# Issue order of the tensor engine's slot in the attention output phase: running moments, output projection and row maxima

A Trainium2 kernel in raw Bass, reviewed for correctness before it was run.

## The reference

~~~python
import numpy as np
import jax
import jax.numpy as jnp
def _softmax(x, axis=-1):
    return jax.nn.softmax(x, axis=axis)
def _gelu(x):
    return jax.nn.gelu(x, approximate=True)
def _silu(x):
    return jax.nn.silu(x)
def _sigmoid(x):
    return jax.nn.sigmoid(x)
def _layernorm(x, axis=-1, eps=1e-5):
    m = jnp.mean(x, axis=axis, keepdims=True)
    v = jnp.var(x, axis=axis, keepdims=True)
    return (x - m) / jnp.sqrt(v + eps)
def _scatter_add(tgt, idx, src, axis=0):
    return tgt.at[idx].add(src)
def _segment_sum(src, seg, n):
    return jax.ops.segment_sum(src, seg, n)
kernel_name = 'mk_conv_attn_hybrid_d2_conv_nhwc128_0202dc'
def setup_inputs(seed: int = 0):
    np.random.seed(seed)
    _w = jnp.asarray
    def _rec_inputs():
        import jax
        import jax.numpy as jnp
        _gk = jax.random.key(seed)
        x = 7.22e-05 + 1 * jax.random.normal(jax.random.fold_in(_gk, 1), (16, 64, 64, 128), jnp.float32)
        return x
    x = _rec_inputs()
    def _L0_conv_setup():
        import jax, jax.numpy as jnp
        import numpy as np
        B, D0, D1, F, U = (16, 64, 64, 128, 128)
        key = jax.random.key(seed)
        ks = jax.random.split(key, 11)
        std = 0.05
        x = jax.random.normal(ks[0], (B, D0, D1, F), jnp.float32)
        def gen(k):
            kw, ku = jax.random.split(k)
            w = jax.random.normal(kw, (F, U), jnp.float32) * std
            u = jax.random.normal(ku, (U, U), jnp.float32) * std
            b = jnp.zeros((U,), jnp.float32)
            return (w, u, b)
        wf0, uf0, bf0 = gen(ks[1])
        wf1, uf1, bf1 = gen(ks[2])
        wi, ui, bi = gen(ks[3])
        wo, uo, bo = gen(ks[4])
        wc, uc, bc = gen(ks[5])
        return dict(x=x, wf0=wf0, uf0=uf0, bf0=bf0, wf1=wf1, uf1=uf1, bf1=bf1, wi=wi, ui=ui, bi=bi, wo=wo, uo=uo, bo=bo, wc=wc, uc=uc, bc=bc)
    _L0_conv_all = _L0_conv_setup()
    _L0_conv_in = {k: v for k, v in _L0_conv_all.items() if k in ('wf0', 'uf0', 'bf0', 'wf1', 'uf1', 'bf1', 'wi', 'ui', 'bi', 'wo', 'uo', 'bo', 'wc', 'uc', 'bc', )}
    del _L0_conv_all
    def _L1_attn_setup():
        import jax, jax.numpy as jnp
        import numpy as np
        HEADS = 8
        DIM = 128
        DIM_HEAD = 16
        LANDMARKS = 64
        PINV_ITERS = 6
        KS = 33
        LN_EPS = 1e-05
        def moore_penrose_pinv(x, iters=PINV_ITERS):
            abs_x = jnp.abs(x)
            col = abs_x.sum(axis=-1).max()
            row = abs_x.sum(axis=-2).max()
            z = jnp.swapaxes(x, -1, -2) / (col * row)
            I = jnp.eye(x.shape[-1], dtype=x.dtype)
            for _ in range(iters):
                xz = x @ z
                z = 0.25 * z @ (13.0 * I - xz @ (15.0 * I - xz @ (7.0 * I - xz)))
            return z
        key = jax.random.key(seed)
        ks = jax.random.split(key, 4)
        b, n, d = (8, 8192, DIM)
        x = jax.random.normal(ks[0], (b, n, d), dtype=jnp.float32)
        gamma = jnp.ones((d,), jnp.float32)
        beta = jnp.zeros((d,), jnp.float32)
        w_qkv = jax.random.normal(ks[1], (d, 3 * HEADS * DIM_HEAD), jnp.float32) * d ** (-0.5)
        w_out = jax.random.normal(ks[2], (HEADS * DIM_HEAD, d), jnp.float32) * (HEADS * DIM_HEAD) ** (-0.5)
        b_out = jnp.zeros((d,), jnp.float32)
        conv_w = jax.random.normal(ks[3], (HEADS, 1, KS, 1), jnp.float32) * KS ** (-0.5)
        return {'x': x, 'gamma': gamma, 'beta': beta, 'w_qkv': w_qkv, 'w_out': w_out, 'b_out': b_out, 'conv_w': conv_w}
    _L1_attn_all = _L1_attn_setup()
    _L1_attn_in = {k: v for k, v in _L1_attn_all.items() if k in ('gamma', 'beta', 'w_qkv', 'w_out', 'b_out', 'conv_w', )}
    del _L1_attn_all
    def _L1_ffn_setup():
        import jax, jax.numpy as jnp
        import numpy as np
        BN_EPS = 1e-05
        key = jax.random.key(seed)
        k1, k2, k3 = jax.random.split(key, 3)
        B, T, I, H = (64, 2048, 128, 128)
        x = jax.random.normal(k1, (B, T, I), dtype=jnp.float32)
        W = jax.random.normal(k2, (H, I), dtype=jnp.float32) * (1.0 / np.sqrt(I))
        V = jnp.linalg.qr(jax.random.normal(k3, (H, H), dtype=jnp.float32))[0]
        gamma = jnp.ones((H,), dtype=jnp.float32)
        beta = jnp.zeros((H,), dtype=jnp.float32)
        return {'x': x, 'W': W, 'V': V, 'gamma': gamma, 'beta': beta}
    _L1_ffn_all = _L1_ffn_setup()
    _L1_ffn_in = {k: v for k, v in _L1_ffn_all.items() if k in ('W', 'V', 'gamma', 'beta', )}
    del _L1_ffn_all
    return {
        "x": x,
        "L0_conv_wf0": _L0_conv_in["wf0"],
        "L0_conv_uf0": _L0_conv_in["uf0"],
        "L0_conv_bf0": _L0_conv_in["bf0"],
        "L0_conv_wf1": _L0_conv_in["wf1"],
        "L0_conv_uf1": _L0_conv_in["uf1"],
        "L0_conv_bf1": _L0_conv_in["bf1"],
        "L0_conv_wi": _L0_conv_in["wi"],
        "L0_conv_ui": _L0_conv_in["ui"],
        "L0_conv_bi": _L0_conv_in["bi"],
        "L0_conv_wo": _L0_conv_in["wo"],
        "L0_conv_uo": _L0_conv_in["uo"],
        "L0_conv_bo": _L0_conv_in["bo"],
        "L0_conv_wc": _L0_conv_in["wc"],
        "L0_conv_uc": _L0_conv_in["uc"],
        "L0_conv_bc": _L0_conv_in["bc"],
        "L1_attn_gamma": _L1_attn_in["gamma"],
        "L1_attn_beta": _L1_attn_in["beta"],
        "L1_attn_w_qkv": _L1_attn_in["w_qkv"],
        "L1_attn_w_out": _L1_attn_in["w_out"],
        "L1_attn_b_out": _L1_attn_in["b_out"],
        "L1_attn_conv_w": _L1_attn_in["conv_w"],
        "L1_ffn_W": _L1_ffn_in["W"],
        "L1_ffn_V": _L1_ffn_in["V"],
        "L1_ffn_gamma": _L1_ffn_in["gamma"],
        "L1_ffn_beta": _L1_ffn_in["beta"],
    }
def reference(x, L0_conv_wf0, L0_conv_uf0, L0_conv_bf0, L0_conv_wf1, L0_conv_uf1, L0_conv_bf1, L0_conv_wi, L0_conv_ui, L0_conv_bi, L0_conv_wo, L0_conv_uo, L0_conv_bo, L0_conv_wc, L0_conv_uc, L0_conv_bc, L1_attn_gamma, L1_attn_beta, L1_attn_w_qkv, L1_attn_w_out, L1_attn_b_out, L1_attn_conv_w, L1_ffn_W, L1_ffn_V, L1_ffn_gamma, L1_ffn_beta):
    import jax
    import jax.numpy as jnp
    def _L0_conv_ref(x, wf0, uf0, bf0, wf1, uf1, bf1, wi, ui, bi, wo, uo, bo, wc, uc, bc):
        import jax, jax.numpy as jnp
        import numpy as np
        B, D0, D1, F, U = (16, 64, 64, 128, 128)
        b, d0, d1, _ = x.shape
        u_dim = uf0.shape[0]
        def proj(w, bias):
            return jnp.einsum('bijf,fu->ijbu', x, w) + bias
        xf0, xf1, xi, xo, xc = (proj(wf0, bf0), proj(wf1, bf1), proj(wi, bi), proj(wo, bo), proj(wc, bc))
        def col_step(carry, cols):
            h_l, c_l = carry
            pf0, pf1, pi, po, pc, h_u, c_u = cols
            f0 = jax.nn.sigmoid(pf0 + h_u @ uf0)
            f1 = jax.nn.sigmoid(pf1 + h_l @ uf1)
            hsum = h_u + h_l
            it = jax.nn.sigmoid(pi + hsum @ ui)
            ot = jax.nn.sigmoid(po + hsum @ uo)
            cp = jnp.tanh(pc + hsum @ uc)
            c = f0 * c_u + f1 * c_l + it * cp
            h = ot * jnp.tanh(c)
            return ((h, c), (h, c))
        def row_step(carry, xs):
            h_up, c_up = carry
            rf0, rf1, ri, ro, rc = xs
            init = (jnp.zeros((b, u_dim), x.dtype), jnp.zeros((b, u_dim), x.dtype))
            _, (h_row, c_row) = jax.lax.scan(col_step, init, (rf0, rf1, ri, ro, rc, h_up, c_up))
            return ((h_row, c_row), h_row)
        init = (jnp.zeros((d1, b, u_dim), x.dtype), jnp.zeros((d1, b, u_dim), x.dtype))
        _, h_all = jax.lax.scan(row_step, init, (xf0, xf1, xi, xo, xc))
        return jnp.transpose(h_all, (2, 0, 1, 3))
    def _L1_attn_ref(x, gamma, beta, w_qkv, w_out, b_out, conv_w):
        import jax, jax.numpy as jnp
        import numpy as np
        HEADS = 8
        DIM = 128
        DIM_HEAD = 16
        LANDMARKS = 64
        PINV_ITERS = 6
        KS = 33
        LN_EPS = 1e-05
        def moore_penrose_pinv(x, iters=PINV_ITERS):
            abs_x = jnp.abs(x)
            col = abs_x.sum(axis=-1).max()
            row = abs_x.sum(axis=-2).max()
            z = jnp.swapaxes(x, -1, -2) / (col * row)
            I = jnp.eye(x.shape[-1], dtype=x.dtype)
            for _ in range(iters):
                xz = x @ z
                z = 0.25 * z @ (13.0 * I - xz @ (15.0 * I - xz @ (7.0 * I - xz)))
            return z
        b, n, d = x.shape
        h, m, dh = (HEADS, LANDMARKS, DIM_HEAD)
        mu = x.mean(-1, keepdims=True)
        var = ((x - mu) ** 2).mean(-1, keepdims=True)
        xn = (x - mu) * jax.lax.rsqrt(var + LN_EPS) * gamma + beta
        qkv = xn @ w_qkv
        q, k, v = jnp.split(qkv, 3, axis=-1)
        to_heads = lambda t: t.reshape(b, n, h, dh).transpose(0, 2, 1, 3)
        q, k, v = (to_heads(q), to_heads(k), to_heads(v))
        q = q * dh ** (-0.5)
        l = n // m
        q_l = q.reshape(b, h, m, l, dh).mean(axis=3)
        k_l = k.reshape(b, h, m, l, dh).mean(axis=3)
        sim1 = jnp.einsum('bhid,bhjd->bhij', q, k_l)
        sim2 = jnp.einsum('bhid,bhjd->bhij', q_l, k_l)
        sim3 = jnp.einsum('bhid,bhjd->bhij', q_l, k)
        attn1 = jax.nn.softmax(sim1, axis=-1)
        attn2 = jax.nn.softmax(sim2, axis=-1)
        attn3 = jax.nn.softmax(sim3, axis=-1)
        attn2_inv = moore_penrose_pinv(attn2)
        out = attn1 @ attn2_inv @ (attn3 @ v)
        res = jax.lax.conv_general_dilated(v, conv_w, window_strides=(1, 1), padding=((KS // 2, KS // 2), (0, 0)), dimension_numbers=('NCHW', 'OIHW', 'NCHW'), feature_group_count=h)
        out = out + res
        out = out.transpose(0, 2, 1, 3).reshape(b, n, h * dh)
        out = out @ w_out + b_out
        return x + out
    def _L1_ffn_ref(x, W, V, gamma, beta):
        import jax, jax.numpy as jnp
        import numpy as np
        BN_EPS = 1e-05
        B, T, H = (x.shape[0], x.shape[1], W.shape[0])
        Wx = jnp.einsum('bti,hi->bth', x, W)
        flat = Wx.reshape(B * T, H)
        mean = jnp.mean(flat, axis=0)
        var = jnp.var(flat, axis=0)
        Wx = ((flat - mean) * jax.lax.rsqrt(var + BN_EPS) * gamma + beta).reshape(B, T, H)
        Vt = V.T
        def step(yt, wx_t):
            yt = jax.nn.sigmoid(wx_t + yt @ Vt)
            return (yt, yt)
        y0 = jnp.zeros((B, H), dtype=Wx.dtype)
        _, ys = jax.lax.scan(step, y0, jnp.swapaxes(Wx, 0, 1))
        return jnp.swapaxes(ys, 0, 1)
    def _gn(v, G=32, eps=1e-5):
        B_, H_, W_, C_ = v.shape
        g = v.reshape(B_, H_, W_, G, C_ // G)
        m = jnp.mean(g, axis=(1, 2, 4), keepdims=True)
        s = jnp.var(g, axis=(1, 2, 4), keepdims=True)
        return ((g - m) / jnp.sqrt(s + eps)).reshape(v.shape)
    def _ln_c(v, eps=1e-6):
        m = jnp.mean(v, axis=-1, keepdims=True)
        s = jnp.var(v, axis=-1, keepdims=True)
        return (v - m) / jnp.sqrt(s + eps)
    def _ln_t(v, eps=1e-5):
        m = jnp.mean(v, axis=-1, keepdims=True)
        s = jnp.var(v, axis=-1, keepdims=True)
        return (v - m) / jnp.sqrt(s + eps)
    def _to_tokens(v):
        B_, H_, W_, C_ = v.shape
        return v.reshape(B_, H_ * W_, C_)
    def _from_tokens(t, like):
        return t.reshape(like.shape)
    x = x + _L0_conv_ref(_gn(x), L0_conv_wf0, L0_conv_uf0, L0_conv_bf0, L0_conv_wf1, L0_conv_uf1, L0_conv_bf1, L0_conv_wi, L0_conv_ui, L0_conv_bi, L0_conv_wo, L0_conv_uo, L0_conv_bo, L0_conv_wc, L0_conv_uc, L0_conv_bc)
    t = _to_tokens(x)
    t = t + _L1_attn_ref(_ln_t(t), L1_attn_gamma, L1_attn_beta, L1_attn_w_qkv, L1_attn_w_out, L1_attn_b_out, L1_attn_conv_w)
    t = t + _L1_ffn_ref(_ln_t(t), L1_ffn_W, L1_ffn_V, L1_ffn_gamma, L1_ffn_beta)
    x = _from_tokens(t, x)
    return x
_drawn_inputs = setup_inputs
def setup_inputs(seed=0):
    import zlib
    import numpy as np
    out = dict(_drawn_inputs(seed))
    spreads = {'L0_conv_bf0': (0.0, 0.1),
     'L0_conv_bf1': (0.0, 0.1),
     'L0_conv_bi': (0.0, 0.1),
     'L0_conv_bo': (0.0, 0.1),
     'L0_conv_bc': (0.0, 0.1),
     'L1_attn_gamma': (1.0, 0.2),
     'L1_attn_beta': (0.0, 0.1),
     'L1_attn_b_out': (0.0, 0.1),
     'L1_ffn_gamma': (1.0, 0.6),
     'L1_ffn_beta': (0.0, 0.8)}
    factors = {}
    for name, (base, spread) in spreads.items():
        noise = np.random.default_rng([zlib.crc32(name.encode()), seed]).standard_normal(out[name].shape)
        drawn = base * np.exp(spread * noise) if base else spread * noise
        out[name] = jnp.asarray(drawn.astype(out[name].dtype))
    for name, factor in factors.items():
        out[name] = (out[name] * factor).astype(out[name].dtype)
    return out
~~~

## The kernel before

This version passed the check below.

Parts that the change does not touch are left out, as marked.

~~~python
from contextlib import ExitStack
import concourse.bass as bass
from concourse import mybir
F32 = mybir.dt.float32
BF16 = mybir.dt.bfloat16
ALU = mybir.AluOpType
ACT = mybir.ActivationFunctionType
AX = mybir.AxisListType
P = 128
B = 16
G = 64
C = 128
TOK = G * G
NT = TOK // P
SETS = 2
LANES = B // SETS
CHAINS = 2
LPC = LANES // CHAINS
PERIOD = G + 1
WIN = 8
GRAIN = 4
LEAST_UP, LEAST_DOWN = 24, 16
STEPS = 192
SLOT = G + 1
GN_GROUP = 4
EPS = 1e-5
class Memory:
    def __init__(self, nc, ctx):
        self.nc, self.ctx = nc, ctx
    def sb(self, name, shape, dt=F32):
        return self.ctx.enter_context(self.nc.sbuf_tensor(name, shape, dt))
    def ps(self, name, shape, dt=F32):
        return self.ctx.enter_context(self.nc.psum_tensor(name, shape, dt))
    def sem(self, name):
        return self.ctx.enter_context(self.nc.semaphore(name))
# ... lines 36 to 42 left out
GATES_W = ["wf0", "wf1", "wc", "wi", "wo"]
GATES_U = ["uf0", "uf1", "uc", "ui", "uo"]
GATES_B = ["bf0", "bf1", "bc", "bi", "bo"]
# ... lines 46 to 59 left out
def group_norm_phase(nc, x, skew, S, weights, biases):
    with ExitStack() as ctx:
        m = Memory(nc, ctx)
        TB, DB = 6, SKEW_STORES
        LASTD = (LANES - 1) % DB
        D = {q: m.sb(f"gn_skew{q}", [P, STEPS * G]) for q in sorted(range(DB), key=lambda q: q != LASTD)}
# ... lines 66 to 80 left out
        def taken(name):
            mine.append(nc.alloc_semaphore(name=name))
# ... lines 83 to 93 left out
        VS = 7
        NK = SETS * LANES
        ALONE = PERIOD * G
# ... lines 97 to 223 left out
PAIRS = STEPS // (2 * WIN)
# ... lines 225 to 237 left out
HEADS, DH, LM = 8, 16, 64
SEG = TOK // LM
PAIRS_H = HEADS // 2
GT = 4
NG = NT // GT
LSTM_RUN = (2 * G - 1) * SLOT
RMAX = bass.bass_isa.ReduceOp.max
# ... lines 245 to 263 left out
VROW = HEADS * (DH + 1)
QUAD = 32
BLOCK_ROWS = C // QUAD
WIDTH = [1 + QUAD * (r + 1) for r in range(BLOCK_ROWS)]
FROM = [sum(WIDTH[:r]) for r in range(BLOCK_ROWS)]
MOMENTS = sum(WIDTH)
SKEW_STORES = 3
class Kept:
    PARTS = 4 * BLOCK_ROWS - 2
# ... lines 273 to 289 left out
PIECE = 16 * SLOT
class Lead:
    CONST, SEL, HEAD = 12, 5, 5
# ... lines 293 to 332 left out
JOINT = (0, 1, PAIRS - 2, PAIRS - 1)
SPLIT0, SPLIT1 = 2 * 2 * WIN, (PAIRS - 2) * 2 * WIN
HALF = G // 2
FIRST = WIN // 2
LEAST = 12
def joint_rows(t):
    return (0, t + 1) if t < SPLIT0 else (t - PERIOD * (SETS - 1) - G + 1, G)
def lstm_phase(nc, sems, spent, S, R, A, skew, hidden, x, wqkv, gamma, beta):
    W, U, BI = GATES_W, GATES_U, GATES_B
    w, bias = S.w, S.bias
    with ExitStack() as ctx:
# ... lines 344 to 364 left out
        BEGIN = 3 + 16 * CHAINS
# ... lines 366 to 372 left out
        VC, VJ = 9, 7
# ... lines 374 to 391 left out
        LO, HI = runs()
# ... lines 393 to 684 left out
def landmark_phase(nc, sems, R, A, s_st, s_last, x, hidden, xnt, tokens, vals):
    with ExitStack() as ctx:
# ... lines 687 to 724 left out
        S = [m.ps(f"a_s{g}", [P, 512]) for g in range(PAIRS_H)]
        turn = m.ps("a_turn", [P, GT, P])
        proj = m.ps("a_proj", [P, 512])
        L = m.ps("a_l", [P, 512])
# ... lines 729 to 735 left out
        SET, CONST, SEL, CTX = 12, A.CONST, A.SEL, 3
        QUARTERS = 4
        NL = PAIRS_H * NG
        SLOTS = {2: (0, 6), 3: (6, 12), 4: (12, 18), 5: (18, 23), 6: (23, 28), 7: (28, 32)}
        ROUNDED = {0: range(0, 2), 1: range(2, 3), 2: range(3, 4), 3: range(4, 5), 4: range(5, 7), 5: range(7, 8)}
# ... lines 741 to 1252 left out
PINV_ITERS = 6
NP = B * PAIRS_H
PCH = 8
NQ = NP // 2
QCH = 8
NQC = NQ // QCH
TAPS = 33
EDGE = 32
BAND = P + 2 * EDGE
CONST = 12
# ... lines 1263 to 1298 left out
def pinv_phase(nc, sems, R, E, K, band, xnt, tokens, vals, taps, wqkv, w_out, b_out, ffn_wT):
    with ExitStack() as ctx:
# ... lines 1301 to 1341 left out
        HEAD = [slice(0, LM), slice(LM, 2 * LM)]
        TILES = [(r, side) for side in range(2) for r in range(2)]
        EARLY, LATE = (0, 1), (2, 3)
        FREE = 2
        DONE = {(0, 0): 1, (0, 1): 2, (1, 0): 3, (1, 1): 4, (0, 2): 5, (0, 3): 6, (1, 2): 7, (1, 3): 8}
# ... lines 1347 to 1571 left out
def output_phase(nc, sems, R, E, K, xnt, tokens, vals, recips, scaled):
    with ExitStack() as ctx:
# ... lines 1574 to 1600 left out
        names = """merge conv convc qm qc ql lp max mt neg s1 exp pv denc pvc rec att ct add wo res
                   loss scaled based bn pow u centre moments""".split()
        s = {n: sems.sem("o_" + n) for n in names}
        s.update(E.s)
# ... lines 1605 to 1609 left out
        SETUP = 4
# ... lines 1611 to 1623 left out
        def follows(c, k, last):
            return c + k < NG or not last
        def precedes(c, k, first):
            return c >= k or not first
        def at(b, c):
# ... lines 1629 to 1631 left out
        def _(sp):
# ... lines 1633 to 1659 left out
                wait(sp, "att", nth(b, c) - 2)
                sp.dma_start(rden[c % 2][:, :], recips.unsqueeze(1).broadcast_to([HEADS, DH, 512])).then_inc(s_rden, 16)
            def slot(b, c, q, first, last):
                if precedes(c, 4, first):
                    store_scaled(b, c - 4)
                if precedes(c, 3, first) and follows(c, 1, last):
                    wait(sp, "res", nth(b, c - 3))
                    load_base(*at(b, c + 1))
                if precedes(c, 1, first):
                    spread(b, c - 1)
                if c < GT and b + 1 < B:
                    wait(sp, "conv", NG * (b + 1))
                    load_v(b + 1, 1, c)
                if c >= GT and b + 2 < B:
                    wait(sp, "conv", NG * (b + 1) + GT)
                    load_v(b + 2, 0, c - GT)
                if precedes(c, 1, first):
                    broadcast(b, c - 1)
                pack(b, c)
                if follows(c, 6, last):
                    wait(sp, "qm", nth(b, c + 2))
                    load_tokens(*at(b, c + 6))
            wait(sp, "conv", GT)
            for piece in range(GT):
                load_v(1, 0, piece)
            for c in range(4, 6):
                wait(sp, "qm", c - 3)
                load_tokens(0, c)
            each_image(sp, slot)
            spread(B - 1, NG - 1)
            broadcast(B - 1, NG - 1)
            for c in range(NG - 4, NG):
                store_scaled(B - 1, c)
            for q in range(2):
                sp.wait_ge(s_ust[q], 16 * B * NG // 2)
        @block.gpsimd
        def _(pool):
            pool.wait_ge(s["const"], CONST)
            pool.wait_ge(s["mask"], PAIRS_H)
            pool.wait_ge(s["pair"], 1)
            pool.wait_ge(s["keep"], 4)
            pool.wait_ge(s["w"], 64)
            def set_keys(b, q):
                if b:
                    pool.tensor_tensor(kb_lp[q][:, :, :], R.head_mask[:, :, :], R.k_lm[:, b:b + 1, :].broadcast_to([C, HEADS, LM]), ALU.mult
                                       ).then_inc(s["setup"], 1)
                pool.wait_ge(s["setup"], SETUP * b + 1)
            def set_pairs(b, q):
                pool.tensor_tensor(kb[q][:, :, :], pair_mask[:, :, :], R.k_lm[:, b:b + 1, :].broadcast_to([C, 2, LM]), ALU.mult
                                   ).then_inc(s["setup"], 1)
                pool.wait_ge(s["setup"], SETUP * b + 2)
            def set_contexts(b, q, h):
                rows = slice(LM * h, LM * h + LM)
                if b:
                    wait(pool, "based", nth(b - 1, GT + h - 1))
                pool.tensor_tensor(zb[q][rows, :, DH * h:DH * h + DH], R.ctx[rows, b:b + 1, :, :].rearrange("p a g d -> p (a g) d"),
                                   one[rows, :].unsqueeze(2).broadcast_to([LM, PAIRS_H, DH]), ALU.mult).then_inc(s["setup"], 1)
                pool.wait_ge(s["setup"], SETUP * b + 3 + h)
            def mask(b, c):
                wait(pool, "denc", 2 * nth(b, c) - 1)
                wait(pool, "merge", nth(b, c) - 2)
                pool.tensor_tensor(pvs[c % 2][:, :], even[c % 2][:, :], keep[0][:, :].broadcast_to([C, 512]), ALU.mult
                                   ).then_inc(s["pvc"], 1)
            def norm(b, c):
                n = nth(b, c) - 1
                b0, c0 = at(b, c)
                r = K.rstd[:, b0, GT * c0:GT * c0 + GT]
                wait(pool, "bn", n + 1)
                pool.tensor_tensor(vare[:, :], mv[:, :, 1], eps[:, :], ALU.add).then_inc(s["pow"], 1)
                pool.wait_ge(s["pow"], 2 * n + 1)
                pool.tensor_tensor(r, vare[:, :], half[:, :], ALU.pow).then_inc(s["pow"], 1)
                pool.wait_ge(s["pow"], 2 * n + 2)
                wait(pool, "moments", n - 1)
                if n >= 2:
                    pool.wait_ge(s_ust[c % 2], 8 * (n - c % 2))
                pool.tensor_tensor(u[c % 2][:, :, 1:1 + C], t2s[c % 2][:, :, :], r.unsqueeze(2).broadcast_to([P, GT, C]), ALU.mult
                                   ).then_inc(s["u"], 1)
            def base(b, c):
                n = nth(b, c) - 1
                tile = bs[c % 4][:, :, :]
                wait(pool, "scaled", GT * (n + 1))
                pool.tensor_tensor(tile, tile, bout[:, :].unsqueeze(1).broadcast_to([P, GT, C]), ALU.add).then_inc(s["based"], 1)
            def slot(b, c, q, first, last):
                if precedes(c, 1, first):
                    mask(b, c - 1)
                if precedes(c, 3, first):
                    norm(b, c - 3)
                if precedes(c, 1, first):
                    base(b, c - 1)
                if not last:
                    if c == 2:
                        wait(pool, "s1", nth(b, 1))
                        set_keys(b + 1, 1 - q)
                    if c == 3:
                        set_pairs(b + 1, 1 - q)
                    if c in (4, 5):
                        set_contexts(b + 1, 1 - q, c - 4)
            set_keys(0, 0)
            set_pairs(0, 0)
            for h in range(2):
                set_contexts(0, 0, h)
            for k in range(2):
                pool.memset(u[k][:, :, 0:1], 1.0).then_inc(K.ready, 1)
            each_image(pool, slot)
            base(B - 1, NG - 1)
            mask(B - 1, NG - 1)
            norm(B - 1, NG - 3)
            norm(B - 1, NG - 2)
            norm(B - 1, NG - 1)
        @block.tensor
        def _(pe):
            pe.wait_ge(s["w"], 64)
            pe.wait_ge(s["const"], CONST)
            pe.wait_ge(s["mask"], PAIRS_H)
            pe.wait_ge(s["pair"], 2)
            def queries(b, c):
                pe.wait_ge(*loaded(s_xl, *at(b, c)))
                wait(pe, "qc", nth(b, c) - 1)
                nc.tensor.matmul(bank_q[:, :], w[:, :], xnT[c % 4][:, :], start=True, stop=True).then_inc(s["qm"], 1)
            def row_maxima(b, c, r, q):
                if r == 0:
                    wait(pe, "ql", nth(b, c))
                    wait(pe, "setup", SETUP * (b + (c == NG) + 1))
                    wait(pe, "neg", nth(b, c) - 1)
                for k in range(2):
                    for half in range(2):
                        if k == 0:
                            wait(pe, "max", GT * (nth(b, c) - 1) + 2 * r + half - 1)
                        rows, heads = slice(LM * half, LM * half + LM), slice(PAIRS_H * half, PAIRS_H * half + PAIRS_H)
                        token = P * (2 * r + k)
                        ml = nc.tensor.matmul(bank_l[half][:, 2 * P * k:2 * P * k + 2 * P], q_lp[c % 2][rows, token:token + P],
                                              kb_lp[q][rows, heads, :].rearrange("c h l -> c (h l)"), start=True, stop=True)
                        if k == 1:
                            ml.then_inc(s["lp"], 1)
            def turn_maxima(b, c):
                wait(pe, "max", GT * nth(b, c))
                for k in range(GT):
                    mt = nc.tensor.matmul(bank_l[0][:, P * k:P * k + P], m1[:, k, :], E.ident_lp[:, :], start=True, stop=True)
                mt.then_inc(s["mt"], 1)
            def scores(b, c, q):
                wait(pe, "neg", nth(b, c))
                wait(pe, "denc", 2 * (nth(b, c) - 1))
                wait(pe, "qc", min(nth(b, c) + 2, B * NG))
                wait(pe, "convc", min(NG + nth(b, c) - 1, B * NG))
                for g in range(PAIRS_H):
                    rows = slice(QUAD * g, QUAD * g + QUAD)
                    nc.tensor.matmul(bank_s[g][:, :], ind[rows, :, :].rearrange("c a l -> c (a l)"), negm[c % 2][rows, :],
                                     start=True, stop=False)
                for g in range(PAIRS_H):
                    rows = slice(QUAD * g, QUAD * g + QUAD)
                    ms = nc.tensor.matmul(bank_s[g][:, :], kb[q][rows, :, :].rearrange("c a l -> c (a l)"), qT[c % 4][rows, :],
                                          start=False, stop=True)
                ms.then_inc(s["s1"], 1)
            def weigh(b, c, q):
                wait(pe, "exp", PAIRS_H * nth(b, c))
                for h in range(2):
                    rows = slice(LM * h, LM * h + LM)
                    for g in range(PAIRS_H):
                        mp = nc.tensor.matmul(bank_pv[h][QUAD * g:QUAD * g + QUAD, :], zb[q][rows, g, :], p1[g][rows, :],
                                              start=True, stop=True)
                mp.then_inc(s["pv"], 1)
            def convolve(b, c, out):
                half, pair = c // GT, c % GT
                pe.wait_ge(s_v[half], 128 * (b + 1))
                turns = out.rearrange("p (n e) -> p n e", e=2 * DH)
                for a in range(2):
                    h = 2 * pair + a
                    for side in range(2):
                        mm = nc.tensor.matmul(turns[LM * side:LM * side + LM, :, DH * a:DH * a + DH], bands[:, h, :],
                                              v[half][side][:, :, (DH + 1) * h:(DH + 1) * h + DH], start=True, stop=True,
                                              skip_group_check=True)
                mm.then_inc(s["conv"], 1)
            def turn_convolved(b, c, q):
                wait(pe, "res", nth(b, c) - 1)
                for k in range(GT):
                    mt = nc.tensor.transpose(bank_x[:, k, :], res[q][:, GT * (c % NG) + k, :], R.ident[:, :])
                mt.then_inc(s["ct"], 1)
            def project(b, c):
                wait(pe, "add", nth(b, c))
                for k in range(GT):
                    mt = nc.tensor.matmul(bank_x[:, k, :], oT[:, P * k:P * k + P], wo[:, :], start=True, stop=True)
                mt.then_inc(s["wo"], 1)
            def moments(b, c):
                n = nth(b, c)
                wait(pe, "u", n)
                if n == 1:
                    pe.wait_ge(K.ready, K.PARTS + 2)
                    wait(pe, "centre", 2)
                for k in range(GT):
                    for g in range(P // QUAD):
                        r = (g - k) % BLOCK_ROWS
                        mm = nc.tensor.matmul(bank_m[QUAD * g:QUAD * g + QUAD, FROM[r]:FROM[r] + WIDTH[r]],
                                              u[c % 2][:, k, 1 + QUAD * r:1 + QUAD * r + QUAD], u[c % 2][:, k, 0:WIDTH[r]],
                                              start=n == 1 and k == 0, stop=n == B * NG and k == GT - 1, skip_group_check=True)
                mm.then_inc(s["moments"], 1)
            def slot(b, c, q, first, last):
                scores(b, c, q)
                nq = q if c + 1 < NG else 1 - q
                if follows(c, 1, last):
                    row_maxima(b, c + 1, 0, nq)
                if precedes(c, 3, first):
                    project(b, c - 3)
                if follows(c, 1, last):
                    row_maxima(b, c + 1, 1, nq)
                if precedes(c, 4, first):
                    moments(b, c - 4)
                weigh(b, c, q)
                if follows(c, 3, last):
                    queries(b, c + 3)
                if follows(c, 1, last):
                    turn_maxima(b, c + 1)
                if not last:
                    convolve(b + 1, c, bank_conv[:, :])
                if precedes(c, 2, first):
                    turn_convolved(b, c - 2, q if c >= 2 else 1 - q)
            nc.tensor.matmul(bank_m[:, 0:C], E.avg[:, :], fw[:, :], start=True, stop=True).then_inc(s["centre"], 1)
            pe.wait_ge(s_band, 16)
            queries(0, 0)
            for c in range(NG):
                wait(pe, "convc", c - 2)
                convolve(0, c, bank_s[c % 3][:, :])
                if c in (1, 3):
                    queries(0, (c + 1) // 2)
                if c in (GT, GT + 2):
                    row_maxima(0, 0, (c - GT) // 2, 0)
            turn_maxima(0, 0)
            wait(pe, "convc", NG)
            each_image(pe, slot)
            project(B - 1, NG - 3)
            turn_convolved(B - 1, NG - 2, 1)
            moments(B - 1, NG - 4)
            project(B - 1, NG - 2)
            turn_convolved(B - 1, NG - 1, 1)
            moments(B - 1, NG - 3)
            project(B - 1, NG - 1)
            moments(B - 1, NG - 2)
            moments(B - 1, NG - 1)
        @block.scalar
        def _(act):
            def copy_queries(b, c):
                wait(act, "qm", nth(b, c))
                wait(act, "s1", nth(b, c) - 4)
                wait(act, "ql", nth(b, c) - 4)
                nc.scalar.activation(qT[c % 4][:, :], bank_q[:, :], ACT.Copy, scale=DH ** -0.5).then_inc(s["qc"], 1)
            def negate(b, c):
                wait(act, "mt", nth(b, c))
                nc.scalar.activation(negm[c % 2][:, :], bank_l[0][:, :], ACT.Copy, scale=-1.0).then_inc(s["neg"], 1)
            def copy_convolved(b, c, q, bank):
                half, pair = c // GT, c % GT
                wait(act, "conv", NG * b + c + 1)
                nc.scalar.activation(res[q][:, NT // 2 * half:NT // 2 * half + NT // 2, 2 * DH * pair:2 * DH * pair + 2 * DH],
                                     bank.rearrange("p (n e) -> p n e", e=2 * DH), ACT.Copy).then_inc(s["convc"], 1)
            def round_queries(b, c):
                wait(act, "qc", nth(b, c))
                wait(act, "lp", GT * (nth(b, c) - 2))
                nc.scalar.activation(q_lp[c % 2][:, :], qT[c % 4][:, :], ACT.Copy).then_inc(s["ql"], 1)
            def scale_base(b, c, tiles):
                act.wait_ge(*loaded(s_bl, b, c))
                for k in tiles:
                    n = GT * c + k
                    nc.scalar.activation(bs[c % 4][:, k, :], bs[c % 4][:, k, :], ACT.Identity, scale=R.gain[:, b, n:n + 1],
                                         bias=R.loss[:, b, n:n + 1]).then_inc(s["scaled"], 1)
            def copy_weighed(b, c):
                wait(act, "pv", nth(b, c))
                if nth(b, c) > 2:
                    act.wait_ge(s_packed, 32 * (nth(b, c) - 2))
                wait(act, "pvc", nth(b, c) - 2)
                nc.scalar.activation(even[c % 2][:, :], bank_pv[0][:, :], ACT.Copy).then_inc(s["denc"], 1)
                wait(act, "merge", nth(b, c) - 2)
                nc.scalar.activation(odd[c % 2][:, :], bank_pv[1][:, :], ACT.Copy).then_inc(s["denc"], 1)
            def slot(b, c, q, first, last):
                for g in range(PAIRS_H):
                    if g == 0:
                        wait(act, "s1", nth(b, c))
                    nc.scalar.activation(p1[g][:, :], bank_s[g][:, :], ACT.Exp).then_inc(s["exp"], 1)
                scale_base(b, c, range(2))
                if follows(c, 2, last):
                    round_queries(b, c + 2)
                copy_weighed(b, c)
                if follows(c, 3, last):
                    copy_queries(b, c + 3)
                if follows(c, 1, last):
                    negate(b, c + 1)
                if not last:
                    copy_convolved(b + 1, c, 1 - q, bank_conv[:, :])
                scale_base(b, c, range(2, 4))
            act.wait_ge(s["keep"], 4)
            nc.scalar.activation(R.loss[:, :, :], R.loss[:, :, :], ACT.Copy, scale=-1.0).then_inc(s["loss"], 1)
            copy_queries(0, 0)
            for c in range(NG):
                copy_convolved(0, c, 0, bank_s[c % 3][:, :])
                if c in (1, 3):
                    copy_queries(0, (c + 1) // 2)
                if c in (2, 3):
                    round_queries(0, c - 2)
            act.wait_ge(s["loss"], 1)
            negate(0, 0)
            each_image(act, slot)
            wait(act, "moments", B * NG)
            nc.scalar.activation(K.sums[:, :], bank_m[:, 0:MOMENTS], ACT.Copy).then_inc(K.ready, 1)
        @block.vector
        def _(dve):
            dve.wait_ge(s["const"], CONST)
            dve.wait_ge(s["keep"], 4)
            def maxima(b, c, n):
                r, half = n // 2, n % 2
                wait(dve, "lp", GT * (nth(b, c) - 1) + n + 1)
                wait(dve, "mt", nth(b, c) - 1)
                nc.vector.tensor_reduce(m1[:, 2 * r:2 * r + 2, LM * half:LM * half + LM].rearrange("p k (g r) -> p k g r", r=QUAD)[:, :, :, 0:2],
                                        bank_l[half][:, :].rearrange("p (k g a l) -> p k g a l", k=2, g=2, a=2), AX.X, ALU.max
                                        ).then_inc(s["max"], 1)
            def residual(b, c):
                out = t2s[c % 2]
                wait(dve, "pow", 2 * (nth(b, c) - 1) - 1)
                wait(dve, "u", nth(b, c) - 2)
                wait(dve, "wo", nth(b, c))
                wait(dve, "based", nth(b, c))
                nc.vector.tensor_tensor(out[:, :, :], bank_x[:, :, :], bs[c % 4][:, :, :], ALU.add).then_inc(s["res"], 1)
                wait(dve, "res", nth(b, c))
                for k in range(GT):
                    nc.vector.bn_stats(st[:, k, :], out[:, k, :])
                dve.drain()
                for k in range(GT):
                    ms = nc.vector.bn_aggr(mv[:, k, :], st[:, k:k + 1, :])
                ms.then_inc(s["bn"], 1)
            def add_convolved(b, c):
                wait(dve, "att", nth(b, c))
                wait(dve, "ct", nth(b, c))
                wait(dve, "wo", nth(b, c) - 1)
                nc.vector.tensor_tensor(oT[:, :], att[c % 2][:, :], bank_x[:, :, :].rearrange("c k t -> c (k t)"), ALU.add).then_inc(s["add"], 1)
            def reciprocals(b, c):
                dve.wait_ge(s_packed, 32 * nth(b, c))
                if nth(b, c) > 1:
                    dve.wait_ge(s_spread, 32 * (nth(b, c) - 1))
                nc.vector.reciprocal(rec_packed[:, :], den_packed[:, :]).then_inc(s["rec"], 1)
            def merge(b, c):
                wait(dve, "pvc", nth(b, c))
                wait(dve, "add", nth(b, c) - 2)
                nc.vector.scalar_tensor_tensor(out=att[c % 2][:, :], in0=odd[c % 2][:, :], scalar=keep[1][:, 0:1], in1=pvs[c % 2][:, :],
                                               op0=ALU.mult, op1=ALU.add).then_inc(s["merge"], 1)
            def normalise(b, c):
                wait(dve, "merge", nth(b, c))
                dve.wait_ge(s_rden, 16 * nth(b, c))
                nc.vector.tensor_tensor(att[c % 2][:, :], att[c % 2][:, :], rden[c % 2][:, :], ALU.mult).then_inc(s["att"], 1)
            def slot(b, c, q, first, last):
                if follows(c, 1, last):
                    for k in range(GT):
                        maxima(b, c + 1, k)
                if precedes(c, 3, first):
                    residual(b, c - 3)
                if precedes(c, 1, first):
                    reciprocals(b, c - 1)
                if precedes(c, 2, first):
                    normalise(b, c - 2)
                    add_convolved(b, c - 2)
                if precedes(c, 1, first):
                    merge(b, c - 1)
            wait(dve, "centre", 1)
            nc.vector.tensor_tensor(K.fwc[:, :], fw[:, :], bank_m[:, 0:C], ALU.subtract).then_inc(s["centre"], 1)
            for k in range(GT):
                maxima(0, 0, k)
            each_image(dve, slot)
            residual(B - 1, NG - 3)
            reciprocals(B - 1, NG - 1)
            merge(B - 1, NG - 1)
            normalise(B - 1, NG - 2)
            add_convolved(B - 1, NG - 2)
            residual(B - 1, NG - 2)
            normalise(B - 1, NG - 1)
            add_convolved(B - 1, NG - 1)
            residual(B - 1, NG - 1)
RT = P
RC = 32
CHUNKS = RT // RC
BLOCKS = TOK // RT
PIECES = 4
PT = RC // PIECES
FILL = 512
def recurrence_phase(nc, sems, K, scaled, ffn_v_t, gamma, beta, out):
    with ExitStack() as ctx:
        m = Memory(nc, ctx)
        UB = 5
        vT = m.sb("f_vT", [C, C])
        gam = m.sb("f_gamma", [C, 1])
        bet = m.sb("f_beta", [C, 1])
        ident = m.sb("f_ident", [P, P])
        stack = m.sb("f_stack", [P, QUAD])
        full = m.sb("f_full", [C, 1 + C])
        prod = m.sb("f_prod", [C, C])
        mean = m.sb("f_mean", [C, 2])
        square = m.sb("f_square", [C, 1])
        vare = m.sb("f_vare", [C, 1])
        half = m.sb("f_half", [C, 1])
        one = m.sb("f_one", [C, 1])
        warm = m.sb("f_warm", [C, 1])
        rstd = m.sb("f_rstd", [C, 1])
        scale = m.sb("f_scale", [C, 1])
        moved = m.sb("f_moved", [C, 1])
        shift = m.sb("f_shift", [C, 1])
        std = m.sb("f_std", [P, B, NT])
        ub = [m.sb(f"f_u{k}", [P, B, C]) for k in range(UB)]
        zT = [m.sb(f"f_zT{q}", [C, RT, B]) for q in range(2)]
        wxn = [m.sb(f"f_wxn{q}", [C, RT, B]) for q in range(2)]
        y = [m.sb(f"f_y{q}", [C, RT, B]) for q in range(2)]
        sums = [m.sb(f"f_sum{q}", [P, B, C]) for q in range(2)]
        idle = m.sb("f_idle", [C, FILL], BF16)
# ... lines 2066 to 2087 left out
        GR = B // 4
# ... lines 2089 to 2356 left out
WEIGHTS = ["wf0", "uf0", "bf0", "wf1", "uf1", "bf1", "wi", "ui", "bi", "wo", "uo", "bo", "wc", "uc", "bc"]
def program(nc, args, out):
    def scratch(name, shape):
        return nc.dram_tensor(name, shape, F32, kind="Internal").ap()
# ... lines 2361 to 2370 left out
    with ExitStack() as ctx:
        sems = Memory(nc, ctx)
        S = Shared(sems)
        spent = group_norm_phase(nc, args["x"], skew, S, lstm, lstm)
        K = Kept(sems, sems)
        with ExitStack() as attention:
            R = Resident(Memory(nc, attention), S)
            with ExitStack() as landmark:
                A = Lead(Memory(nc, landmark), sems)
                s_st, s_last = lstm_phase(nc, sems, spent, S, R, A, skew, hidden, args["x"], attn["w_qkv"], attn["gamma"], attn["beta"])
                for sem in spent[:-SKEW_STORES]:
                    nc.release_semaphore(sem)
                landmark_phase(nc, sems, R, A, s_st, s_last, args["x"], hidden, xnt, tokens, vals)
            E = Early(Memory(nc, attention), sems)
# ... lines 2385 to 2387 left out
def kernel(**inputs):
# ... lines 2389 to 2393 left out
    for name, value in inputs.items():
# ... lines 2395 to 2402 left out
        args[name] = nc.dram_tensor(f"in_{name}", a.shape, mybir.dt.from_np(a.dtype), kind="ExternalInput").ap()
    out = nc.dram_tensor("out", (B, TOK, C), F32, kind="ExternalOutput").ap()
# ... lines 2405 to 2408 left out
~~~

## The change

Each tensor-engine slot accumulates the running moments of the normalised tokens from four chunks back. The change issues that accumulation right after the first half of the next chunk's row maxima and ahead of the output projection of the chunk three back. The moments need only `u`, which an earlier slot's work produces, so they can fill the time in which the projection waits for the vector engine's `add`. The matmuls, their operands and all semaphore counts stay the same.

~~~diff
--- before.py
+++ after.py
@@ -1856,14 +1856,14 @@
                 scores(b, c, q)
                 nq = q if c + 1 < NG else 1 - q
                 if follows(c, 1, last):
                     row_maxima(b, c + 1, 0, nq)
+                if precedes(c, 4, first):
+                    moments(b, c - 4)
                 if precedes(c, 3, first):
                     project(b, c - 3)
                 if follows(c, 1, last):
                     row_maxima(b, c + 1, 1, nq)
-                if precedes(c, 4, first):
-                    moments(b, c - 4)
                 weigh(b, c, q)
                 if follows(c, 3, last):
                     queries(b, c + 3)
                 if follows(c, 1, last):
~~~

## The check

The check is the build for the chip, then a run in the instruction-level simulator with its race detector on. The run must end, and the outputs must be finite and agree with the reference within bounds. The ways it can end:

A. it passes
B. a data race: two accesses to the same memory (SBUF, PSUM or DRAM) that nothing orders, a PSUM bank conflict among them
C. a semaphore race: a wait that different increments can meet, or an increment or clear that is not ordered with a wait and can change what the wait sees
D. deadlock or hang: instructions wait on each other for ever, whether the build finds the cycle, the simulator stops, or the run times out
E. NaN or inf turns up in an output or on the way
F. wrong values: finite, but they differ from the reference by more than the check allows
G. a read of memory that was never written or still holds another tile's data, or an access out of bounds
H. the build refuses the kernel: no space, an operand or instruction that the hardware rules do not allow, or a check of the builder such as low-precision accumulation
I. the chip stops the program with an error

## The review, before the run

Number the chunks i = NG*b + c, and read `nth` as i + 1, as its uses imply. The tensor slot i now runs scores(i), row_maxima(i+1, 0), moments(i-4), project(i-3), row_maxima(i+1, 1), weigh(i) and the rest. Only the place of moments has changed.

**Deadlock.** This is the main risk, because the `u` wait now stands before `project` and before the second half of `row_maxima`.
- moments(i-4) needs norm(i-4), which runs in gpsimd slot i-1. That needs `bn` from residual(i-4), in vector slot i-1.
- That vector slot first runs the four maxima(i, ·). They need `lp` from both halves of row_maxima(i, ·), in tensor slot i-1.
- residual(i-4) then needs `wo` from project(i-4), also in tensor slot i-1. It needs `based` from gpsimd slot i-3, and `pow` and `u` from norm(i-5) and norm(i-6).
- project(i-4) needs `add` from vector slot i-2. That in turn needs `ct` from tensor slot i-2 and the merge and normalise chain of slots i-3 and i-2.
- norm(i-4) also waits for `moments` at i-5, which is moments(i-6) in tensor slot i-2. It waits for `s_ust` of store i-6, which sync issues in its slot i-2.
- gpsimd's mask(i-2), ahead of norm(i-4), needs `denc` from weigh(i-2) and `merge` of chunk i-4.

Every edge ends in a tensor slot before i, so no wait reaches the project(i-3) or row_maxima(i+1, 1) that now follow.

**First trip and tail.** `precedes(c, 4, first)` first holds at image 0, c = 4.
- The n == 1 waits are `K.ready` at PARTS + 2 = 16 and `centre` at 2. The two `u` memsets and the centre subtract come before `each_image` on their engines. The 14 parts are counted in code not shown, and the wait was there before.
- The last slot issues moments(NG-5) then project(NG-4). The tail is unchanged and starts with project(NG-3), so each chunk is still covered once and in order.

**Lost ordering.** moments no longer follows that slot's `add` and second-half `max` waits.
- It reads only `u[c % 2]`, covered by `wait(pe, "u", n)`.
- Its constant column is covered by the `K.ready` wait.
- The buffer is rewritten two chunks later under `wait(pool, "moments", n - 1)`.
- norm is the only in-loop consumer of `moments`. Its `bn` wait already implies a later project and later row maxima than the old order supplied.

**PSUM.** The visible names need twelve banks (four `bank_s`, two `bank_l`, two `bank_pv`, `bank_q`, `bank_conv`, `bank_x`, `bank_m`), so some share.
- The waits in `scores` on `denc`, `qc` and `convc` fit `bank_pv`, `bank_q` and `bank_conv` lying on the four score banks. With `bank_l`, `bank_x` and `bank_m` that makes eight.
- `bank_m` then stands alone and holds 33 + 65 + 97 + 129 = 324 columns.
- `bank_x` still alternates through `ct`, `add`, `wo` and `res`, and `bank_l` through `max`, `mt` and `neg`. None of these waits moved.

**Accumulation.** At n == 1, k == 0 each of the four starting matmuls writes its own 32-partition quadrant. The Trainium skill's PSUM page says a starting matmul clears its bits over the bank and the quadrants it writes, so the four do not clear one another. Later k fill the other columns with the bits clear. The chunk order of the sum is unchanged, so its values are too.

**Semaphores.** No increment was added, removed or moved to another engine. `lp` still gets four per chunk; `moments` and `wo` get one each. The final `wait(act, "moments", B * NG)` still sees 128.

**Shapes, dtypes, space.** Nothing here changed, and no instruction is new.

**Least trust.** The earlier `u` wait deserves the least trust. It holds back the second half of `row_maxima`, which feeds the same vector stream that later `u` needs. The one-slot distance above closes it. The allocation lines left out, which would confirm that `bank_m` is alone, come second.

Chances: A 95, B 1.5, C 0.5, D 1.5, E 0.2, F 0.7, G 0.2, H 0.3, I 0.1.

Forecast: A

## The result

The version passed the check. It also gave the right result on a Trainium2 chip.

## An earlier try

An earlier version of this change failed with a data race:

~~~text
PsumBankConflict: PSUM bank conflict (core 0): PE WRITE(o_bank_s3) and the earlier Activation READ(o_bank_s3) both use PSUM bank 3, partitions 0-31, and nothing orders them: the earlier instruction is Activation instruction #3244 and engine PE is only synchronized with Activation instructions through #3240. Two engines may not access one 2048-byte PSUM bank within the same 32-partition quadrant at the same time, reads included and whether or not their bytes overlap (here partitions 0-127 on Activation and 0-127 on PE): the bank is one single-ported RAM per partition and the hardware does not arbitrate. On trn2 the NEFF runs to completion and NRT reports TRAINIUM_NC_ERROR_TYPE_PSUM_COLLISION (NRT_EXEC_COMPLETED_WITH_ERR, code 1004), a colliding read can return corrupted data and a colliding Activation or DVE write is mostly dropped; measured for every pairing of a PE write, an Activation read or write and a DVE read or write in one block, clean across quadrants and across banks. Order the two with a semaphore wait, or put them on different banks. (neuron-cc's scheduler fences such pairs, in a pass concourse does not run; Tile serializes the accesses to each PSUM bank.)
[cut]
~~~

From that version to this one:

~~~diff
--- before.py
+++ after.py
@@ -1851,33 +1851,33 @@
                         mm = nc.tensor.matmul(bank_m[QUAD * g:QUAD * g + QUAD, FROM[r]:FROM[r] + WIDTH[r]],
                                               u[c % 2][:, k, 1 + QUAD * r:1 + QUAD * r + QUAD], u[c % 2][:, k, 0:WIDTH[r]],
                                               start=n == 1 and k == 0, stop=n == B * NG and k == GT - 1, skip_group_check=True)
                 mm.then_inc(s["moments"], 1)
             def slot(b, c, q, first, last):
                 scores(b, c, q)
                 nq = q if c + 1 < NG else 1 - q
                 if follows(c, 1, last):
                     row_maxima(b, c + 1, 0, nq)
+                if precedes(c, 4, first):
+                    moments(b, c - 4)
                 if precedes(c, 3, first):
                     project(b, c - 3)
                 if follows(c, 1, last):
                     row_maxima(b, c + 1, 1, nq)
+                weigh(b, c, q)
                 if follows(c, 3, last):
                     queries(b, c + 3)
-                weigh(b, c, q)
                 if follows(c, 1, last):
                     turn_maxima(b, c + 1)
                 if not last:
                     convolve(b + 1, c, bank_conv[:, :])
                 if precedes(c, 2, first):
                     turn_convolved(b, c - 2, q if c >= 2 else 1 - q)
-                if precedes(c, 4, first):
-                    moments(b, c - 4)
             nc.tensor.matmul(bank_m[:, 0:C], E.avg[:, :], fw[:, :], start=True, stop=True).then_inc(s["centre"], 1)
             pe.wait_ge(s_band, 16)
             queries(0, 0)
             for c in range(NG):
                 wait(pe, "convc", c - 2)
                 convolve(0, c, bank_s[c % 3][:, :])
                 if c in (1, 3):
                     queries(0, (c + 1) // 2)
                 if c in (GT, GT + 2):
~~~

## Which parts matter

Each of these was run through the same check:

- the change without its part at lines 1860 to 1860 (from `if precedes(c, 3, first):`) of the kernel before: deadlocked ("DeadlockException: Deadlock detected! / simulate(): machine quiescent with 7 timeline(s) still parked — deadlock: /   core 0 I-38677: parked on SemWait { wait: SyncWait { sync_type: semaphore, id: 237, ant_name: Some("o_u"), wait_mode: sem_ge_imm, wait_value: Some(3), wait_reg: None }, receive_overhead_ns: 0 }")
- the change without its part at lines 1864 to 1865 (from `if precedes(c, 4, first):`) of the kernel before: failed with a data race ("PsumBankConflict: PSUM bank conflict (core 0): PE WRITE(o_bank_m) and the earlier Activation READ(o_bank_m) both use PSUM bank 6, partitions 0-31, and nothing orders them: the earlier instruction is Activation instruction #5019 and engine PE is only synchronized with Activation instructions through #5012. Two engines may not access one 2048-byte PSUM bank within the same 32-partition quadrant at the same time, reads included and whether or not their bytes overlap (here partitions 0-127 on Activation and 0-31 on PE): the bank is one single-ported RAM per ")

## Why

The change moves one block within the tensor engine's slot. It holds because the block still runs once per slot, its inputs come from earlier slots, and the waits that guard shared banks keep their places.

**One insertion, one deletion.** With the insertion left out, `moments` leaves the slot, and only the four tail calls remain. The third trip of gpsimd's `norm` (n = 2) then stops at `wait(pool, "moments", n - 1)`, which asks for 1. That stands before its increment of `u`, so `u` stays at 2. One reported park is on `o_u` at 3. The tensor engine's tail calls ask for 125 and more, so that wait is not theirs. By the code it is not the vector engine's either: `residual` asks for 3 at the fifth chunk, but `merge` for the sixth chunk comes earlier in that stream and waits for a `pvc` that gpsimd gives only after the blocked `norm`. The park fits sync's `store_scaled` for the third chunk, whose body is left out.

With the deletion left out, each slot issues `moments` twice. The slots cover 124 chunks, so there are 248 increments, plus 4 in the tail, 252 in all. `wait(act, "moments", B * NG)` asks for 128 and is met long before the tail. The copy into `K.sums` then reads `bank_m` while matmuls still write it, which is the reported conflict on `o_bank_m`. The second to the 124th chunk would also have been counted twice, while the first chunk's second call carries `start` again and begins its sums afresh; that run stopped at the race before any value could show it.

**The earlier `u` wait.** `moments(i-4)` now stands ahead of `project(i-3)`. Its `u` comes from gpsimd's `norm(i-4)` in slot i-1, after vector's `residual(i-4)` in slot i-1, after `project(i-4)` in tensor slot i-1. Every tensor-engine link lies in an earlier slot. The slip that breaks this is a distance of three: `moments(i-3)` ahead of `project(i-3)` would wait on a `u` that needs that later `project`. This variant was not run.

**Reuse of `u`.** `norm` of chunk k+2 rewrites the buffer that `moments(k)` read in tensor slot k+4. It waits for `moments`, and also for `bn`, which needs `project(k+2)` in tensor slot k+5. The new order keeps both.

**The score banks.** The earlier try raced on `o_bank_s3`. It had `queries` ahead of `weigh`. `scores` cannot be the writer at fault: its `neg` and `denc` waits follow the previous slot's exponentials. The code fits `bank_q` being another name for `bank_s[3]`: the prologue's convolutions use only `bank_s[c % 3]`, queries run between them, and `scores` waits on `qc`. In that reading, `queries(i+3)` itself waits only for its loaded tokens and an earlier `qc`. The line that orders it after the exponential of slot i is `wait(pe, "exp", PAIRS_H * nth(b, c))` inside `weigh`. The passing version keeps `weigh` before `queries`.

**Accumulation.** The chunk order into `bank_m` is unchanged. Of the matmuls in `moments`, only the first call's k == 0 ones carry `start`, each on its own quadrant.

**Not settled.** The lines that bind `bank_q` are left out, so the alias is inferred. The earlier try also had `moments` at the slot's end; no run changes the `weigh` and `queries` order alone. No timing is shown, so whether the new order saves time is open.

## On a chip

A simulator pass leaves open whether real engine timing and leftover PSUM written-bits change the sums; the Trainium skill's PSUM page says those bits persist across executions and that a starting matmul clears them over the bank and the quadrants it writes. By the code each of the four starting matmuls covers its own quadrant, and the chip run gave the right result. Nothing shown says whether the new order is faster.

## The review in hindsight

The forecast was right. The deciding step was the slot-by-slot chain from `moments(i-4)` back through `norm`, `residual` and `project(i-4)`, closed with "Every edge ends in a tensor slot before i". The checks that each chunk is covered once and that the final wait "still sees 128" are the two things the runs with a part left out broke.

One gap is real. On PSUM the review named the waits in `scores` as fitting shared score banks, which covers `scores` overwriting the other names. It did not name what covers the opposite direction, `queries` writing while the exponential still reads. That is the `exp` wait in `weigh`, placed ahead of `queries`; on the reading above, the earlier try failed there. The change leaves that order alone, so the forecast did not suffer.

## What to carry to other kernels

When a block is moved within an engine's in-order slot, trace each of its waits back to the producers and check that none needs work that now follows it. Check also that insertion and deletion come together: a missing call starves waits, and a doubled call lets a fixed count be met while writes are still under way. Where several names may share a PSUM bank, look for waits inside neighbouring blocks that order the bank only by standing earlier in the slot.
